# A change to a kernel

A Trainium2 kernel in raw Bass. Each change is traced through the code before it is run; then its result is given, and at the end why.

## The inputs

From the reference program:

~~~python
kernel_name = 'mk_adaln_d1_jaxref_r4_9f3fa3'
~~~

The reference program's inputs, by name, type and shape:

~~~text
L0_attn_x: float32 [1, 4096, 256]
L0_attn_mem: float32 [64, 256]
L0_attn_wq: float32 [256, 256]
L0_attn_wk: float32 [256, 256]
L0_attn_wv: float32 [256, 256]
L0_attn_wo: float32 [256, 256]
L0_attn_w1: float32 [1024, 256]
L0_attn_b1: float32 [1024]
L0_attn_w2: float32 [256, 1024]
L0_attn_b2: float32 [256]
L0_attn_lin1: float32 [256, 256]
L0_attn_lin2: float32 [256, 256]
L0_attn_alpha: float32 []
L0_attn_theta: float32 []
L0_ffn_wg: float32 [64, 256]
L0_ffn_shared_w1: float32 [1536, 256]
L0_ffn_shared_w2: float32 [256, 768]
L0_ffn_expert_w1: float32 [64, 1536, 256]
L0_ffn_expert_w2: float32 [64, 256, 768]
L0_c: float32 [1, 256]
L0_wmod: float32 [256, 1536]
~~~

## The kernel

This version passes the check below. Parts that the changes do not touch are left out, as marked.

~~~python
import math
from contextlib import ExitStack
import concourse.bass as bass
from concourse import mybir
F32 = mybir.dt.float32
F32R = mybir.dt.float32r
BF16 = mybir.dt.bfloat16
I32 = mybir.dt.int32
U32 = mybir.dt.uint32
ALU = mybir.AluOpType
ACT = mybir.ActivationFunctionType
AX = mybir.AxisListType.X
P = 128
D = 256
DC = D // P
HID = 1024
HC = HID // P
HEADS = 4
DH = D // HEADS
MEM = 64
TOKENS = 4096
TILES = TOKENS // P
CH = 512
TPC = CH // P
CHUNKS = TOKENS // CH
# ... lines 26 to 28 left out
FFN = 768
# ... lines 30 to 33 left out
ROW = D + E + 1
# ... lines 35 to 38 left out
def wait_past(engine, sem, value):
    if isinstance(value, int) and value <= 0:
        return
    engine.wait_ge(sem, value)
# ... lines 43 to 45 left out
def flat(a):
    names = "abcd"[:len(a.shape) - 1]
    return a.rearrange(f"p {' '.join(names)} -> p ({' '.join(names)})")
# ... lines 49 to 51 left out
        ins = nc.tensor.matmul(out, a, b, start=first and i == 0, stop=last and i == 2, skip_group_check=True)
# ... lines 53 to 65 left out
def inverse_sqrt(dve, done, calls, y, var, t):
    ops = [
        lambda: dve.tensor_scalar(var, var, EPS, None, ALU.add),
        lambda: dve.tensor_scalar(t.bitcast(I32), var.bitcast(I32), 1, None, ALU.logical_shift_right),
        lambda: dve.tensor_scalar(y.bitcast(I32), t.bitcast(I32), -1.0, float(0x5F3759DF), ALU.mult, ALU.add),
    ] + [
        lambda: dve.tensor_tensor(t, y, y, ALU.mult),
        lambda: dve.scalar_tensor_tensor(out=t, in0=t, scalar=-0.5, in1=var, op0=ALU.mult, op1=ALU.mult),
        lambda: dve.scalar_tensor_tensor(out=y, in0=t, scalar=1.5, in1=y, op0=ALU.add, op1=ALU.mult),
    ] * RSQRT_STEPS
    for k, op in enumerate(ops):
        op().then_inc(done, 1)
        dve.wait_ge(done, calls * RSQRT_OPS + k + 1)
def shared_buffers(nc, ctx, inner):
    def sb(where, name, shape, dt=F32):
        return where.enter_context(nc.sbuf_tensor(name, shape, dt))
    return {
        "mod": sb(ctx, "mod", [P, 6, D]),
        "ident": sb(ctx, "ident", [P, P]),
# ... lines 85 to 87 left out
        "w1T": [sb(inner, f"w1T_{part}", [P, DC, HID], F32R) for part in ("high", "low")],
        "w2T": [sb(inner, f"w2T_{part}", [P, HC, D], F32R) for part in ("high", "low")],
# ... lines 90 to 94 left out
def memory_stage(nc, T, buf, psum, S):
    with ExitStack() as ctx:
        def sb(name, shape, dt=F32):
            return ctx.enter_context(nc.sbuf_tensor("a_" + name, shape, dt))
        def split(name, shape):
            return sb(name + "_high", shape, F32R), sb(name + "_low", shape, F32R)
        w1T, w2T, mod, ident, b1c, b2c = (buf[k] for k in ("w1T", "w2T", "mod", "ident", "b1c", "b2c"))
        wqk = sb("wqk", [P, 2, DC, D])
        wv = split("wv", [P, DC, D])
        woT = sb("woT", [P, DC, D])
        w2n = split("w2n", [P, DC, HID])
        b1row = sb("b1row", [P, HID])
# ... lines 107 to 114 left out
        masks = sb("masks", [P, 4, 2 * P])
        fill = sb("fill", [P, 2, ROW])
        slot_id = sb("slot_id", [P, 2], I32)
        dW1T = sb("dW1T", [P, DC, HID])
        dW2 = sb("dW2", [P, DC, HID])
        dz_sum = sb("dz_sum", [P, HID])
        db = sb("db", [P, HC + DC])
        om, dz, zb, sg = (buf["early"][:, p * HID:(p + 1) * HID] for p in range(4))
        stats = sb("stats", [P, TILES, 6])
        moments = sb("moments", [P, TILES, 2])
        rstd = sb("rstd", [P, TILES])
        half = sb("half", [P, TILES])
        offset = sb("offset", [P, TILES])
        x_in = [sb(f"x_in{p}", [P, D]) for p in range(2)]
        xm = sb("xm", [P, D])
# ... lines 130 to 135 left out
        logit = sb("logit", [P, HEADS, 2 * P])
        peak = sb("peak", [P, HEADS])
# ... lines 138 to 141 left out
        prob = sb("prob", [P, HEADS, 2 * P])
        probT = sb("probT", [P, HEADS, 2, P])
        oT = sb("oT", [P, DC, P])
        swa = sb("swa", [P, D])
# ... lines 146 to 165 stand in the diff
            return nc.tensor.matmul(out, lhsT, rhs, start=first, stop=last, skip_group_check=True)
        LAST = TILES
        w1_again = [flat(t[:]) for t in (prob, probT)]
        w2_again = [flat(logit[:]), zb]
# ... lines 170 to 178 left out
        def known(n, least):
            return not isinstance(n, int) or n >= least
        x_rows = T["x"]
        x_chunks = T["x"].rearrange("(c t p) d -> c p t d", p=P, t=TPC)
# ... lines 183 to 210 stand in the diff
                sp.wait_ge(S("xn"), n) if known(n, 1) else sp.wait_ge(S("xm"), 1)
                sp.dma_start(x_in[p][:], x_rows[bass.ds((n + 1) * P, P), :]).then_inc(S(f"x_in{p}"), 16)
# ... lines 213 to 222 left out
            def clear_slots(i):
                part = bass.ds(i * CLEARED, CLEARED)
                for half, rows in enumerate((P, CAP_B)):
                    sp.dma_start(slots[half * P:half * P + rows, part, :],
# ... lines 227 to 233 stand in the diff
                sp.dma_start(T["out"][TOKENS + half * P:TOKENS + half * P + rows, :], fill[0:rows, half, 0:D])\
                    .then_inc(S("spare_out"), 16)
            clear_slots(0)
            with sp.Fori(1, TILES // 2 - 1) as i:
# ... lines 238 to 245 left out
            for k in range(DC):
                sp.dma_start(w1_again[k], T["w1T"][:, k, :]).then_inc(S("w1_again"), 16)
            sp.wait_ge(S("prob_exp"), LAST + 1)
            sp.wait_ge(S("h"), LAST + 1)
            sp.wait_ge(S("om"), LAST + 1)
            for k in range(DC):
                sp.dma_start(w2_again[k], T["w2n"][:, k, :]).then_inc(S("w2_again"), 16)
            keep_swaT(LAST)
            sp.wait_ge(S("slots_out"), 2 * 16 * E // CLEARED)
            sp.wait_ge(S("spare_out"), 32)
            sp.wait_ge(S("xT_out"), 16 * TILES)
# ... lines 257 to 276 stand in the diff
                pool.affine_select(out=a, in_=a, compare_op=ALU.is_ge, fill=NEG, base=0,
                                   pattern=[[-1, P]], channel_multiplier=1)
                b = masks[:, m, prev * P:(prev + 1) * P]
                pool.affine_select(out=b, in_=b, compare_op=ALU.is_gt, fill=NEG, base=0,
                                   pattern=[[1, P]], channel_multiplier=-1).then_inc(S("banded"), 1)
            pool.wait_ge(S("banded"), 4)
# ... lines 283 to 294 stand in the diff
                    .then_inc(S(name), 1)
            def sums(m):
                pool.wait_ge(S("dz"), 2 * m + 2)
                wait_past(pool, S("dz_sum"), m)
                pool.tensor_tensor(dz_sum[:], dz_sum[:], dz[:], ALU.add).then_inc(S("dz_sum"), 1)
            def body(n, q, pairs):
                pool.wait_ge(S("xm_high"), n + 1)
                wait_past(pool, S("dW_mm"), 4 * n - 8)
                pool.tensor_tensor(xms[q][1][:], xm[:], xms[q][0][:].bitcast(F32), ALU.subtract)\
# ... lines 304 to 310 stand in the diff
                                   ALU.mult).then_inc(S("prob"), 1)
                pool.wait_ge(S("sg"), n + 1)
                wait_past(pool, S("hT_mm"), 2 * n)
                wait_past(pool, S("h_low"), n)
                pool.tensor_tensor(h[:], zb[:], sg[:], ALU.mult).then_inc(S("h"), 1)
                pool.wait_ge(S("om"), n + 1)
                pool.wait_ge(S("h"), n + 1)
                pool.tensor_tensor(om[:], h[:], om[:], ALU.mult).then_inc(S("h_om"), 1)
                pool.wait_ge(S("h_om"), n + 1)
                wait_past(pool, S("dz"), 2 * n)
                pool.tensor_tensor(gp[:], om[:], sg[:], ALU.add).then_inc(S("gp"), 1)
# ... lines 322 to 335 stand in the diff
        @block.scalar
        def _(act):
# ... lines 338 to 345 stand in the diff
                wait_past(act, S("xT_out"), (n - 1) * 16)
                act.copy(flat(xT[:]), bank(6, D)).then_inc(S("xT"), 1)
                wait_past(act, S("z_mm"), 2 * n)
                act.copy(flat(xTs[0][:]), bank(6, D)).then_inc(S("xT_high"), 1)
            def normalise(n, p, loads):
                act.wait_ge(S(f"x_in{p}"), loads * 16)
                m = n - 1
                act.activation(psum[6][:, D:2 * D], x_in[p][:], ACT.Identity, scale=rstd[:, bass.ds(m, 1)],
                               bias=offset[:, bass.ds(m, 1)]).then_inc(S("xn"), 1)
            def error_high(m, pm):
                act.wait_ge(S("e"), m + 1)
                wait_past(act, S("dW_mm"), 4 * m - 4 - 4 * pm)
                act.copy(es[pm][0][:], e[:]).then_inc(S("e_high"), 1)
                act.wait_ge(S("eT_mm"), m + 1)
                wait_past(act, S("dh_mm"), 2 * m)
                act.copy(flat(eT[0][:]), bank(2, D)).then_inc(S("eT_high"), 1)
                wait_past(act, S("swaT_out"), (m - 1) * 16)
# ... lines 363 to 368 stand in the diff
                       .then_inc(S("dz_high"), 1)
            def body(n, q, pairs):
# ... lines 371 to 373 left out
                if not known(n, 1):
                    act.wait_ge(S("kv_zero"), 1)
# ... lines 376 to 381 stand in the diff
                if known(n, 1):
                    error_high(n - 1, 1 - p)
                act.wait_ge(S("xm"), n + 1)
                wait_past(act, S("dW_mm"), 4 * n - 8)
                act.copy(xms[q][0][:], xm[:]).then_inc(S("xm_high"), 1)
# ... lines 387 to 396 left out
                wait_past(act, S("gp"), n)
                act.activation(sg[:], zb[:], ACT.Sigmoid).then_inc(S("sg"), 1)
                act.activation(om[:], zb[:], ACT.Sigmoid, scale=-1.0).then_inc(S("om"), 1)
                if n is not LAST:
# ... lines 401 to 406 stand in the diff
                for g in range(2):
                    act.wait_ge(S("hT_mm"), 2 * n + g + 1)
                    wait_past(act, S("pred_mm"), n)
                    act.copy(flat(hT[0][:, 4 * g:4 * g + 4, :]), bank(3 + g)).then_inc(S("hT_high"), 1)
                if n is not LAST:
                    turned(n + 1)
                if known(n, 1):
# ... lines 414 to 430 stand in the diff
            act.wait_ge(S("rates"), 1)
            for name, pieces in (("w2", w2_again), ("w1", w1_again)):
# ... lines 433 to 435 left out
            for g in range(4):
                if g == 2:
                    for k in range(DC):
                        act.wait_ge(S("w1_new"), k + 1)
                        act.copy(w1T[0][:, k, :], dW1T[:, k, :]).then_inc(S("w_high"), 1)
                act.wait_ge(S("w2T_mm"), g + 1)
                act.copy(flat(w2T[0][:, 2 * g:2 * g + 2, :]), bank(g)).then_inc(S("w_high"), 1)
        @block.vector
# ... lines 444 to 457 stand in the diff
            dve.wait_ge(S("ones"), 1)
# ... lines 459 to 497 stand in the diff
                dve.tensor_tensor(xn, xn, mod[:, 1, :], ALU.mult).then_inc(S("xm_scaled"), 1)
                dve.wait_ge(S("xT_mm"), n)
                dve.wait_ge(S("xm_low"), n)
                dve.wait_ge(S("xm_scaled"), n)
                dve.tensor_tensor(xm[:], xn, mod[:, 0, :], ALU.add).then_inc(S("xm"), 1)
# ... lines 503 to 516 left out
            def grad_z(m):
                dve.wait_ge(S("gp"), m + 1)
                wait_past(dve, S("dz_high"), 2 * m)
                wait_past(dve, S("dz_low"), 2 * m)
                wait_past(dve, S("dz_sum"), m)
                for g in range(2):
                    dve.wait_ge(S("dh_mm"), 2 * m + g + 1)
                    dve.tensor_tensor(dz[:, g * CH:(g + 1) * CH], bank((7, 0)[g]), gp[:, g * CH:(g + 1) * CH],
                                      ALU.mult).then_inc(S("dz"), 1)
# ... lines 526 to 531 left out
            def gather_dW(b, into, banks):
                for j in range(4):
# ... lines 534 to 536 left out
                    dve.tensor_tensor(part, part, bank(banks[j]), ALU.add).then_inc(S("dW"), 1)
            def body(n, q, pairs):
                p = q % 2
                first = not known(n, 1)
                mask = n if not known(n, 2) else 2 + p
                dve.wait_ge(S("qk_high"), n + 1)
                dve.tensor_tensor(flat(qT[1][:]), bank(0, D), flat(qT[0][:]).bitcast(F32), ALU.subtract)
# ... lines 544 to 550 stand in the diff
                    wait_past(dve, S("prob_exp"), n)
                    wait_apart(dve, S("s_mm"), n + 1, S("passed_dve"))
                    ins = dve.tensor_tensor_reduce(
                        out=logit[:, s, :], in0=psum[3 + s // 2][:, (s % 2) * D:(s % 2 + 1) * D], in1=masks[:, mask, :],
                        scale=float(DH) ** -0.5, scalar=-3e38, op0=ALU.add, op1=ALU.max, accum_out=peak[:, s:s + 1])
                    if s % 2:
                        ins.then_inc(S("peak"), 1)
# ... lines 558 to 564 stand in the diff
                    wait_past(dve, S("om"), n)
                    dve.tensor_tensor(zb[:, g * CH:(g + 1) * CH], bank(5 + g), b1row[:, g * CH:(g + 1) * CH], ALU.add)\
                       .then_inc(S("zb"), 1)
                dve.wait_ge(S("prob_exp"), n + 1)
# ... lines 569 to 576 stand in the diff
                    gather_dW(n - 2, dW1T if p else dW2, (1, 2, 3, 4))
                if n is not LAST:
                    modulate(n + 1)
                if not first:
                    grad_z(n - 1)
# ... lines 582 to 587 stand in the diff
                    dve.tensor_tensor(flat(hT[1][:, 4 * g:4 * g + 4, :]), bank(3 + g),
                                      flat(hT[0][:, 4 * g:4 * g + 4, :]).bitcast(F32), ALU.subtract)\
# ... lines 590 to 592 left out
                dve.tensor_copy(flat(oT[:]), bank(5, D)).then_inc(S("oT"), 1)
                if n is not LAST:
# ... lines 595 to 600 stand in the diff
                wait_past(dve, S("e_sum"), n)
                dve.tensor_tensor(e[:], bank(7, D), b2row[:], ALU.add).then_inc(S("pred"), 1)
                dve.wait_ge(S("pred"), n + 1)
                if first:
                    dve.tensor_tensor(e[:], e[:], swa[:], ALU.subtract).then_inc(S("e_raw"), 1)
                    dve.wait_ge(S("e_raw"), 1)
                    dve.memset(e[0:P - MEM, :], 0.0).then_inc(S("e"), 1)
                else:
                    dve.tensor_tensor(e[:], e[:], swa[:], ALU.subtract).then_inc(S("e"), 1)
                dve.wait_ge(S("h_high"), n + 1)
# ... lines 611 to 616 stand in the diff
            dve.tensor_scalar(step[:], theta[:], -1.0, None, ALU.mult).then_inc(S("rates"), 1)
            gather_dW(LAST - 1, dW1T, (3, 4, 5, 6))
# ... lines 619 to 624 left out
            for k in range(DC):
                dve.wait_ge(S("w2_kept"), k + 1)
                dve.scalar_tensor_tensor(out=dW2[:, k, :], in0=dW2[:, k, :], scalar=step[:, 0:1],
                                         in1=w2_again[k], op0=ALU.mult, op1=ALU.add).then_inc(S("w2_new"), 1)
            gather_dW(LAST + 1, dW1T, (5, 6, 7, 0))
            for k in range(DC):
                dve.wait_ge(S("dW"), 4 * LAST + 6 + 2 * k)
                dve.wait_ge(S("w1_kept"), k + 1)
                dve.scalar_tensor_tensor(out=dW1T[:, k, :], in0=dW1T[:, k, :], scalar=step[:, 0:1],
                                         in1=w1_again[k], op0=ALU.mult, op1=ALU.add).then_inc(S("w1_new"), 1)
            dve.wait_ge(S("db_mm"), 1)
            dve.tensor_scalar(db[:], bank(4, HC + DC), step[:, 0:1], None, ALU.mult).then_inc(S("db"), 1)
            dve.wait_ge(S("db"), 1)
            dve.scalar_tensor_tensor(out=b1c[:], in0=b1c[:], scalar=keep[:, 0:1], in1=db[:, 0:HC],
                                     op0=ALU.mult, op1=ALU.add)
            dve.scalar_tensor_tensor(out=b2c[:], in0=b2c[:], scalar=keep[:, 0:1], in1=db[:, HC:HC + DC],
                                     op0=ALU.mult, op1=ALU.add).then_inc(S("b_new"), 1)
# ... lines 642 to 665 stand in the diff
                pe.wait_ge(S("xm"), n + 1)
                wait_past(pe, S("zb"), 2 * n)
                for k in range(DC):
                    ins = turn(psum[6][:, k * P:(k + 1) * P], xm[:, k * P:(k + 1) * P])
# ... lines 670 to 678 left out
            def backward(m):
                pe.wait_ge(S("eT_low"), m + 1)
                if not known(m, 1):
                    pe.wait_ge(S("w2n_low"), 1)
# ... lines 683 to 709 left out
            def gradient(n, q):
# ... lines 711 to 714 left out
                for j in part:
# ... lines 716 to 719 left out
                    else:
                        pe.wait_ge(S("peak"), 2 * n + j - 1)
            def hidden_layer(n, g, ks):
                for k in ks:
                    ins = mm_split(nc, bank(5 + g), cut(xTs, slice(None), k, slice(None)),
                                   cut(w1T, slice(None), k, slice(g * CH, (g + 1) * CH)), k == 0, k == DC - 1)
                if ks[-1] == DC - 1:
                    ins.then_inc(S("z_mm"), 1)
            def body(n, q, pairs):
                first = not known(n, 1)
                if first:
                    pe.wait_ge(S("wqk_in"), 16)
                pe.wait_ge(S("xT"), n + 1)
                wait_past(pe, S("dz"), 2 * n - 2)
                for j in range(4):
                    for k in range(DC):
                        ins = mm(psum[0][:, j * P:(j + 1) * P], wqk[:, j // 2, k, (j % 2) * P:(j % 2 + 1) * P],
                                 xT[:, k, :], k == 0, k == DC - 1)
                ins.then_inc(S("qk_mm"), 1)
# ... lines 739 to 752 stand in the diff
                        for b in range(2):
                            rows = slice(b * DH, (b + 1) * DH)
# ... lines 755 to 762 stand in the diff
                    backward(n - 1)
                pe.wait_ge(S("prob"), n + 1)
# ... lines 765 to 774 left out
                for g in range(2):
                    if known(n, 2):
                        pe.wait_ge(S("dW"), 4 * n - 5 + g)
                    for b in range(4):
                        ins = turn(psum[3 + g][:, b * P:(b + 1) * P], h[:, (4 * g + b) * P:(4 * g + b + 1) * P])
# ... lines 780 to 785 stand in the diff
                for c in range(DC):
                    for t in range(2):
                        for b in range(2):
                            hd = 2 * c + b
                            ins = mm(psum[5][b * DH:(b + 1) * DH, c * P:(c + 1) * P],
                                     v[:, t, hd * DH:(hd + 1) * DH], probT[:, HEAD_AT[hd], t, :], t == 0, t == 1)
# ... lines 792 to 798 stand in the diff
                    ins = mm_split(nc, bank(7, D), cut(hT, slice(None), k, slice(None)),
                                   cut(w2T, slice(None), k, slice(None)), k == 0, k == HC - 1)
# ... lines 801 to 816 left out
            for j in gradient_w1(LAST + 1, (0,), (5, 6, 7, 0)):
                if j < 2:
                    pe.wait_ge(S("dW"), 4 * LAST + j - 1)
                else:
                    pe.wait_ge(S("dz"), 2 * LAST + 2)
            pe.wait_ge(S("dz_sum"), LAST + 1)
            pe.wait_ge(S("e_sum"), LAST + 1)
# ... lines 824 to 836 left out
def token_stage(nc, T, buf, psum, S):
    with ExitStack() as ctx:
        def sb(name, shape, dt=F32):
            return ctx.enter_context(nc.sbuf_tensor("b_" + name, shape, dt))
        def split(name, shape):
            return sb(name + "_high", shape, F32R), sb(name + "_low", shape, F32R)
        w1T, w2T, mod, ident, b1c, b2c = (buf[k] for k in ("w1T", "w2T", "mod", "ident", "b1c", "b2c"))
# ... lines 844 to 847 left out
        before = sb("before", [P, P], BF16)
# ... lines 849 to 857 left out
        om = sb("om", [P, TPC, D])
# ... lines 859 to 862 left out
        stats = sb("stats", [P, TPC, 6])
        moments = sb("moments", [P, TPC, 2])
        rstd = sb("rstd", [P, TPC])
        half = sb("half", [P, TPC])
# ... lines 867 to 886 left out
        def bank(b, n=CH):
            return psum[b][:, 0:n]
        def mm(out, lhsT, rhs, first, last):
            return nc.tensor.matmul(out, lhsT, rhs, start=first, stop=last, skip_group_check=True)
# ... lines 891 to 907 left out
        base = g2
        x_rows = T["x"].rearrange("(c t p) d -> p (c t) d", p=P, t=TPC)
# ... lines 910 to 918 left out
        def _(sp):
# ... lines 920 to 927 left out
            def load(c):
                wait_past(sp, S("x2"), c)
                sp.dma_start(x[:], x_rows[:, tiles(c), :]).then_inc(S("x_in"), 16)
            def store(c):
                sp.wait_ge(S("base"), 2 * c)
# ... lines 933 to 962 left out
        def _(pool):
# ... lines 964 to 967 left out
            pool.affine_select(out=before[:], in_=before[:], compare_op=ALU.is_gt, fill=0.0, base=0,
                               pattern=[[1, P]], channel_multiplier=-1)
# ... lines 970 to 995 left out
        def _(act):
# ... lines 997 to 1008 left out
            def late_shared(c, banks):
                def high(j):
# ... lines 1011 to 1384 left out
def expert_stage(nc, T, buf, psum, S):
    with ExitStack() as ctx:
        def sb(name, shape, dt=F32):
            return ctx.enter_context(nc.sbuf_tensor("c_" + name, shape, dt))
        mod, ident = buf["mod"], buf["ident"]
        w1 = [buf["early"][:, 0:DC * 2 * FFN].rearrange("p (k f) -> p k f", k=DC), sb("w1_1", [P, DC, 2 * FFN])]
# ... lines 1391 to 1399 left out
        def mm(out, lhsT, rhs, first, last):
            return nc.tensor.matmul(out, lhsT, rhs, start=first, stop=last, skip_group_check=True)
# ... lines 1402 to 1553 left out
def kernel(**inputs):
# ... lines 1555 to 1558 left out
    def split(w):
        k, n = w.shape
        return np.ascontiguousarray(w.reshape(k // P, P, n).transpose(1, 0, 2))
# ... lines 1562 to 1588 left out
    T = {k: nc.dram_tensor("in_" + k, v.shape, mybir.dt.from_np(v.dtype), kind="ExternalInput").ap()
         for k, v in arrays.items()}
    T["out"] = nc.dram_tensor("out_rows", (TOKENS + CAP, D), F32, kind="ExternalOutput").ap()
    T["xT"] = nc.dram_tensor("xT_tiles", (TOKENS, D), F32, kind="Internal").ap()
    T["swaT"] = nc.dram_tensor("swaT_tiles", (TOKENS, D), F32, kind="Internal").ap()
    T["slots"] = nc.dram_tensor("slots", (E * CAP, ROW), F32, kind="Internal").ap()
# ... lines 1595 to 1597 left out
~~~

## The check

Each version is built for the chip and then run in the instruction-level simulator with its race detector on. The run must end, and the outputs must be finite and agree with the reference within bounds. A version can fail by a data race, a semaphore race, a deadlock, NaN or inf, wrong values, a read of memory that it has not written, or a refusal by the build. The simulator fills memory that was never written with NaN and refuses most reads of bytes that still belong to an earlier tile.

## Change 1, to the kernel above

~~~diff
--- before.py
+++ after.py
@@ -146,20 +146,23 @@
         swaT = sb("swaT", [P, DC, P])
         h = flat(buf["last_row"][:])[:, 0:HID]
         e_sum = flat(buf["last_row"][:])[:, HID:HID + D]
-        hsp = [split(f"h{p}", [P, HID]) for p in range(2)]
         gp = sb("gp", [P, HID])
         hT = split("hT", [P, HC, P])
         e = sb("e", [P, D])
         es = [split(f"e{p}", [P, D]) for p in range(2)]
         eT = split("eT", [P, DC, P])
+        with ExitStack() as at_first:
+            raw = [at_first.enter_context(nc.sbuf_tensor(f"a_raw{i}", [P, HID], F32))[:] for i in range(8)]
         dzs = [split(f"dz{p}", [P, HID]) for p in range(2)]
-        wmod = [t[:].rearrange("p a b -> p (a b)").rearrange("p (k n) -> p k n", k=DC) for t in (logit, prob)]
-        wmod.append(probT[:].rearrange("p a b c -> p (a b c)").rearrange("p (k n) -> p k n", k=DC))
+        hsp = [split(f"h{p}", [P, HID]) for p in range(2)]
+        dz_raw, h_raw = raw[2:4], raw[6:8]
+        wmod = [a.rearrange("p (k n) -> p k n", k=DC) for a in raw[0:3]]
+        MOD_BANK = (7, 0, 7)
         wv_raw = h[:, 0:DC * D].rearrange("p (k n) -> p k n", k=DC)
-        clamp = h[:, 2 * D:4 * D].rearrange("p (k n) -> p k n", k=2)
+        clamp = raw[0][:, 0:2 * D].rearrange("p (k n) -> p k n", k=2)
         cond_w = e[:].rearrange("p (k n) -> p k n", k=DC)
-        x_pre = [a[:].rearrange("p (t d) -> p t d", t=TPC) for a in (om, gp, dz, dz_sum)]
-        PRE = len(x_pre)
+        x_pre = [a.rearrange("p (t d) -> p t d", t=TPC)
+                 for a in (dz_raw[1], h_raw[0], h_raw[1], dz_sum[:], dz_raw[0], dz_raw[1], dz_raw[0], dz_raw[1])]
         def bank(b, n=CH):
             return psum[b][:, 0:n]
         def mm(out, lhsT, rhs, first, last):
@@ -183,28 +186,27 @@
         block = ctx.enter_context(nc.Block())
         @block.sync
         def _(sp):
+            def load_chunk(c):
+                sp.dma_start(x_pre[c], x_chunks[c]).then_inc(S(f"x_pre{c}"), 16)
+            sp.dma_start(x_in[0][P - MEM:P, :], T["mem"]).then_inc(S("mem_in"), 16)
+            sp.dma_start(wqk[:], T["wqkT"]).then_inc(S("wqk_in"), 16)
             sp.dma_start(cond[:], T["c"]).then_inc(S("cond_in"), 16)
-            sp.dma_start(x_in[0][P - MEM:P, :], T["mem"]).then_inc(S("mem_in"), 16)
+            sp.dma_start(wv_raw, T["wvT"]).then_inc(S("wv_in"), 16)
+            for k in range(DC):
+                sp.dma_start(dW1T[:, k, :], T["w1T"][:, k, :]).then_inc(S(f"w1_in{k}"), 16)
+            sp.dma_start(b1row[:], T["b1row"]).then_inc(S("b1row_in"), 16)
             for j in range(3):
-                sp.dma_start(wmod[j], T["wmod"][:, :, j * CH:(j + 1) * CH]).then_inc(S("wmod_in"), 16)
-            def load_chunks(chunks):
-                for c in chunks:
-                    wait_past(sp, S("stats"), c - PRE + 1)
-                    sp.dma_start(x_pre[c % PRE], x_chunks[c]).then_inc(S(f"x_pre{c}"), 16)
-            load_chunks(range(0, 3))
-            sp.dma_start(wqk[:], T["wqkT"]).then_inc(S("wqk_in"), 16)
-            sp.dma_start(wv_raw, T["wvT"]).then_inc(S("wv_in"), 16)
-            sp.dma_start(dW1T[:], T["w1T"]).then_inc(S("w1_in"), 16)
-            sp.dma_start(b1row[:], T["b1row"]).then_inc(S("b1row_in"), 16)
+                sp.dma_start(wmod[j], T["wmod"][:, :, j * CH:(j + 1) * CH]).then_inc(S(f"wmod_in{j}"), 16)
+            load_chunk(0)
+            sp.dma_start(x_in[1][:], x_rows[0:P, :]).then_inc(S("x_in1"), 16)
             sp.dma_start(dW2[:].rearrange("p k n -> p (k n)"), T["w2T"].rearrange("p k n -> p (k n)"))\
               .then_inc(S("w2T_in"), 16)
             sp.dma_start(b2row[:], T["b2row"]).then_inc(S("b1row_in"), 16)
             sp.dma_start(woT[:], T["woT"]).then_inc(S("wo_in"), 16)
-            sp.dma_start(x_in[1][:], x_rows[0:P, :]).then_inc(S("x_in1"), 16)
-            load_chunks(range(3, 5))
-            sp.wait_ge(S("w_low"), 2)
+            sp.wait_ge(S("w_low"), 3)
             sp.dma_start(dW1T[:], T["w2n"]).then_inc(S("w2n_in"), 16)
-            load_chunks(range(5, CHUNKS))
+            for c in range(1, 4):
+                load_chunk(c)
             for name, into in (("b2c", b2c), ("b1c", b1c), ("alpha", alpha), ("theta", theta)):
                 sp.dma_start(into[:], T[name]).then_inc(S("small_in"), 16)
             def step(n, p):
@@ -227,7 +229,14 @@
                                  fill[0:rows, half, :].unsqueeze(1).to_broadcast([rows, CLEARED, ROW]))\
                         .then_inc(S("slots_out"), 16)
             step(0, 0)
+            sp.wait_ge(S("mod_mm"), 3)
+            load_chunk(4)
+            sp.wait_ge(S("stats"), 1)
+            load_chunk(5)
             step(1, 1)
+            for c in (6, 7):
+                sp.wait_ge(S("stats"), c - 1)
+                load_chunk(c)
             step(2, 0)
             sp.wait_ge(S("fill"), 1)
             for half, rows in enumerate((P, CAP_B)):
@@ -257,20 +266,22 @@
             sp.wait_ge(S("swaT_out"), 16 * TILES)
         @block.gpsimd
         def _(pool):
-            pool.memset(ident[:], 0.0)
+            pool.memset(ident[:], 0.0).then_inc(S("ident_zero"), 1)
+            pool.memset(x_in[0][0:P - MEM, :], 0.0).then_inc(S("mem_zero"), 1)
+            pool.wait_ge(S("ident_zero"), 1)
+            pool.affine_select(out=ident[:], in_=ident[:], compare_op=ALU.not_equal, fill=1.0, base=0,
+                               pattern=[[-1, P]], channel_multiplier=1).then_inc(S("ident"), 1)
             pool.memset(ones[:], 1.0).then_inc(S("ones"), 1)
-            pool.memset(x_in[0][0:P - MEM, :], 0.0)
+            pool.wait_ge(S("mem_in"), 16)
+            pool.wait_ge(S("mem_zero"), 1)
+            pool.tensor_copy(xm[:], x_in[0][:]).then_inc(S("xm"), 1)
+            pool.memset(masks[:], 0.0).then_inc(S("zeroed"), 1)
             pool.memset(v[:, 1, :], 0.0)
-            pool.memset(e_sum[:], 0.0)
-            pool.memset(fill[:], 0.0)
-            pool.memset(masks[:], 0.0).then_inc(S("zeroed"), 1)
             pool.wait_ge(S("zeroed"), 1)
             for part in kT:
                 ins = pool.tensor_copy(part[:, :, 1, :], masks[:, 0, :].rearrange("p (c t) -> p c t", c=DC))
             ins.then_inc(S("kv_zero"), 1)
             pool.wait_ge(S("kv_zero"), 1)
-            pool.affine_select(out=ident[:], in_=ident[:], compare_op=ALU.not_equal, fill=1.0, base=0,
-                               pattern=[[-1, P]], channel_multiplier=1).then_inc(S("ident"), 1)
             for m, own in ((0, 0), (1, 1), (2, 0), (3, 1)):
                 prev = 1 - own
                 a = masks[:, m, own * P:(own + 1) * P]
@@ -283,12 +294,13 @@
             pool.memset(masks[:, 0, P:2 * P], NEG)
             pool.memset(masks[:, 0, 0:P - MEM], NEG)
             pool.memset(masks[:, 1, 0:P - MEM], NEG).then_inc(S("masks"), 1)
+            pool.memset(e_sum[:], 0.0)
+            pool.memset(fill[:], 0.0).then_inc(S("fill_zero"), 1)
             pool.iota(slot_id[:, 0:1], pattern=[[0, 1]], base=TOKENS, channel_multiplier=1)
             pool.iota(slot_id[:, 1:2], pattern=[[0, 1]], base=TOKENS + P, channel_multiplier=1).then_inc(S("slot_id"), 1)
             pool.wait_ge(S("slot_id"), 1)
+            pool.wait_ge(S("fill_zero"), 1)
             pool.tensor_copy(fill[:, :, D + E:ROW].bitcast(I32), slot_id[:].unsqueeze(2)).then_inc(S("fill"), 1)
-            pool.wait_ge(S("mem_in"), 16)
-            pool.tensor_copy(xm[:], x_in[0][:]).then_inc(S("xm"), 1)
             def weight_low(i, name, raw, pair):
                 pool.wait_ge(S("w_high"), i)
                 pool.tensor_tensor(flat(pair[1][:]), flat(raw[:]), flat(pair[0][:]).bitcast(F32), ALU.subtract)\
@@ -304,7 +316,7 @@
                     .then_inc(S("xm_low"), 1)
                 if known(n, 2):
                     if not known(n, 3):
-                        pool.wait_ge(S("d_zero"), 1)
+                        pool.wait_ge(S("d_zero"), 2)
                     sums(n - 2)
                 pool.wait_ge(S("prec"), n + 1)
                 pool.tensor_tensor(prob[:], prob[:], prec[:].unsqueeze(2).to_broadcast([P, HEADS, 2 * P]),
@@ -322,14 +334,15 @@
                 pool.wait_ge(S("e"), n + 1)
                 wait_past(pool, S("e_sum"), n)
                 pool.tensor_tensor(e_sum[:], e_sum[:], e[:], ALU.add).then_inc(S("e_sum"), 1)
+                if known(n, 1) and not known(n, 2):
+                    pool.wait_ge(S("stats"), 4)
+                    pool.memset(dz_sum[:], 0.0).then_inc(S("d_zero"), 1)
                 if not known(n, 1):
-                    weight_low(4, "w2n_low", dW1T, w2n)
-                    pool.memset(dz_sum[:], 0.0)
-                    pool.wait_ge(S("w2T_low"), 1)
+                    weight_low(5, "w2n_low", dW1T, w2n)
+                    pool.wait_ge(S("w_low"), 4)
                     pool.wait_ge(S("w2n_low"), 1)
                     pool.memset(dW1T[:], 0.0)
                     pool.memset(dW2[:], 0.0).then_inc(S("d_zero"), 1)
-            weight_low(3, "w2T_low", dW2, w2T)
             tiles(pool, body)
             sums(LAST - 1)
             sums(LAST)
@@ -338,8 +351,8 @@
             act.wait_ge(S("cond_in"), 16)
             act.activation(cond_s[:], cond[:], ACT.Sigmoid).then_inc(S("cond_s"), 1)
             def weight_high(name, raw, high):
-                act.wait_ge(S(name + "_in"), 16)
-                act.copy(flat(high[:]), flat(raw)).then_inc(S("w_high"), 1)
+                act.wait_ge(S(name), 16)
+                act.copy(high, raw).then_inc(S("w_high"), 1)
             def turned(n):
                 act.wait_ge(S("xT_mm"), n + 1)
                 wait_past(act, S("qk_mm"), n)
@@ -363,6 +376,10 @@
                 act.copy(flat(swaT[:]), psum[2][:, D:2 * D]).then_inc(S("swaT"), 1)
             def dz_high(m, pm):
                 wait_past(act, S("dW_mm"), 4 * m - 4 * pm)
+                if not known(m, 1):
+                    act.wait_ge(S("mod"), 1)
+                elif not known(m, 2):
+                    act.wait_ge(S("stats"), CHUNKS)
                 for g in range(2):
                     act.wait_ge(S("dz"), 2 * m + g + 1)
                     act.copy(dzs[pm][0][:, g * CH:(g + 1) * CH], dz[:, g * CH:(g + 1) * CH])\
@@ -376,6 +393,9 @@
                 act.copy(flat(qT[0][:]), bank(0, D))
                 act.copy(kT[0][:, :, p, :], psum[0][:, D:2 * D].rearrange("p (c t) -> p c t", c=DC))\
                    .then_inc(S("qk_high"), 1)
+                if not known(n, 1):
+                    for k in range(DC):
+                        weight_high(f"w1_in{k}", dW1T[:, k, :], w1T[0][:, k, :])
                 act.wait_ge(S("v_mm"), n + 1)
                 wait_past(act, S("o_mm"), n)
                 act.copy(v[:, p, :], bank(1, D)).then_inc(S("v"), 1)
@@ -401,6 +421,8 @@
                     if not known(n, 1):
                         act.wait_ge(S("offset"), 1)
                     normalise(n + 1, 1 - p, pairs + 1)
+                if not known(n, 1):
+                    weight_high("w2T_in", flat(dW2[:]), flat(w2T[0][:]))
                 act.wait_ge(S("probT_mm"), 2 * n + 2)
                 wait_past(act, S("o_mm"), n)
                 act.copy(flat(probT[:, 2:4, :, :]), bank(2)).then_inc(S("probT_hi"), 1)
@@ -414,17 +436,19 @@
                     dz_high(n - 1, 1 - p)
                 act.wait_ge(S("h"), n + 1)
                 wait_past(act, S("dW_mm"), 4 * n - 4 - 4 * p)
+                if known(n, 1) and not known(n, 2):
+                    act.wait_ge(S("stats"), 3)
                 act.copy(hsp[p][0][:], h[:]).then_inc(S("h_high"), 1)
                 act.wait_ge(S("swa_mm"), n + 1)
                 wait_past(act, S("eT_mm"), n)
                 wait_past(act, S("e"), n)
                 act.copy(swa[:], psum[7][:, D:2 * D]).then_inc(S("swa"), 1)
                 if not known(n, 1):
-                    weight_high("w2n", dW1T[:], w2n[0])
-            weight_high("wv", wv_raw, wv[0])
-            weight_high("w1", dW1T[:], w1T[0])
+                    weight_high("w2n_in", flat(dW1T[:]), flat(w2n[0][:]))
+                if known(n, 3) and not known(n, 4):
+                    act.wait_ge(S("offset"), 2)
             turned(0)
-            weight_high("w2T", dW2[:], w2T[0])
+            weight_high("wv_in", flat(wv_raw), flat(wv[0][:]))
             tiles(act, body)
             error_high(LAST, 0)
             dz_high(LAST, 0)
@@ -444,14 +468,12 @@
         def _(dve):
             def weight_low(i, raw, pair):
                 dve.wait_ge(S("w_high"), i)
-                dve.tensor_tensor(flat(pair[1][:]), flat(raw), flat(pair[0][:]).bitcast(F32), ALU.subtract)\
-                   .then_inc(S("w_low"), 1)
-            def statistics(chunks):
-                for c in chunks:
-                    dve.wait_ge(S(f"x_pre{c}"), 16)
-                    for t in range(TPC):
-                        ins = dve.bn_stats(stats[:, c * TPC + t, :], x_pre[c % PRE][:, t, :])
-                    ins.then_inc(S("stats"), 1)
+                dve.tensor_tensor(pair[1], raw, pair[0].bitcast(F32), ALU.subtract).then_inc(S("w_low"), 1)
+            def statistics(c):
+                dve.wait_ge(S(f"x_pre{c}"), 16)
+                for t in range(TPC):
+                    ins = dve.bn_stats(stats[:, c * TPC + t, :], x_pre[c][:, t, :])
+                ins.then_inc(S("stats"), 1)
             dve.wait_ge(S("cond_s"), 1)
             dve.tensor_tensor(cond_s[:], cond_s[:], cond[:], ALU.mult).then_inc(S("cond_silu"), 1)
             dve.wait_ge(S("cond_silu"), 1)
@@ -459,39 +481,36 @@
             for k in range(DC):
                 ins = dve.tensor_scalar(cond_w[:, k, :], ones[:], cond_s[:, k:k + 1], None, ALU.mult)
             ins.then_inc(S("cond_w"), 1)
-            statistics(range(0, 3))
-            weight_low(1, wv_raw, wv)
-            dve.wait_ge(S("mod_mm"), 1)
-            for j in range(3):
-                ins = dve.tensor_copy(flat(mod[:, 2 * j:2 * j + 2, :]), bank(j))
-            ins.then_inc(S("mod_copied"), 1)
-            weight_low(2, dW1T[:], w1T)
-            dve.wait_ge(S("mod_copied"), 1)
-            for j in (1, 4):
-                dve.tensor_scalar(mod[:, j, :], mod[:, j, :], 1.0, None, ALU.add)
-            for j, g in enumerate((2, 5)):
-                dve.scalar_tensor_tensor(out=clamp[:, j, :], in0=mod[:, g, :], scalar=-1.0, in1=mod[:, g, :],
-                                         op0=ALU.mult, op1=ALU.max).then_inc(S("clamped"), 1)
-                dve.wait_ge(S("clamped"), 3 * j + 1)
-                dve.tensor_scalar(clamp[:, j, :], clamp[:, j, :], 0.25, None, ALU.max)
-                dve.tensor_scalar(mod[:, g, :], mod[:, g, :], 0.0, 2.0, ALU.is_ge, ALU.mult).then_inc(S("clamped"), 1)
-                dve.wait_ge(S("clamped"), 3 * j + 2)
-                dve.scalar_tensor_tensor(out=mod[:, g, :], in0=mod[:, g, :], scalar=-1.0, in1=clamp[:, j, :],
-                                         op0=ALU.add, op1=ALU.mult).then_inc(S("clamped"), 1)
-            dve.wait_ge(S("clamped"), 6)
-            dve.memset(peak[:], 0.0).then_inc(S("mod"), 1)
-            def deviations():
-                dve.wait_ge(S("stats"), CHUNKS)
-                for t in range(TILES):
+            def modulation(j):
+                dve.wait_ge(S("mod_mm"), j + 1)
+                dve.tensor_copy(flat(mod[:, 2 * j:2 * j + 2, :]), bank(MOD_BANK[j])).then_inc(S("mod_copied"), 1)
+            def scale_of(j):
+                dve.tensor_scalar(mod[:, j, :], mod[:, j, :], 1.0, None, ALU.add).then_inc(S("mod_scale"), 1)
+            def clamps():
+                dve.wait_ge(S("mod_copied"), 3)
+                scale_of(4)
+                for j, g in enumerate((2, 5)):
+                    dve.scalar_tensor_tensor(out=clamp[:, j, :], in0=mod[:, g, :], scalar=-1.0, in1=mod[:, g, :],
+                                             op0=ALU.mult, op1=ALU.max).then_inc(S("clamped"), 1)
+                    dve.wait_ge(S("clamped"), 3 * j + 1)
+                    dve.tensor_scalar(clamp[:, j, :], clamp[:, j, :], 0.25, None, ALU.max)
+                    dve.tensor_scalar(mod[:, g, :], mod[:, g, :], 0.0, 2.0, ALU.is_ge, ALU.mult)\
+                       .then_inc(S("clamped"), 1)
+                    dve.wait_ge(S("clamped"), 3 * j + 2)
+                    dve.scalar_tensor_tensor(out=mod[:, g, :], in0=mod[:, g, :], scalar=-1.0, in1=clamp[:, j, :],
+                                             op0=ALU.add, op1=ALU.mult).then_inc(S("clamped"), 1)
+                dve.wait_ge(S("clamped"), 6)
+                dve.memset(peak[:], 0.0).then_inc(S("mod"), 1)
+            def deviations(call, chunks, seen):
+                cols = slice(chunks[0] * TPC, (chunks[-1] + 1) * TPC)
+                dve.wait_ge(S("stats"), seen)
+                for t in range(cols.start, cols.stop):
                     ins = dve.bn_aggr(moments[:, t, :], stats[:, t, :])
                 ins.then_inc(S("moments"), 1)
-                dve.wait_ge(S("moments"), 1)
-                inverse_sqrt(dve, S("rstd"), 0, rstd[:], moments[:, :, 1], half[:])
-                dve.scalar_tensor_tensor(out=offset[:], in0=moments[:, :, 0], scalar=-1.0, in1=rstd[:],
+                dve.wait_ge(S("moments"), call + 1)
+                inverse_sqrt(dve, S("rstd"), call, rstd[:, cols], moments[:, cols, 1], half[:, cols])
+                dve.scalar_tensor_tensor(out=offset[:, cols], in0=moments[:, cols, 0], scalar=-1.0, in1=rstd[:, cols],
                                          op0=ALU.mult, op1=ALU.mult).then_inc(S("offset"), 1)
-            dve.wait_ge(S("mod"), 1)
-            dve.wait_ge(S("b1row_in"), 32)
-            dve.wait_ge(S("masks"), 1)
             def modulate(n):
                 dve.wait_ge(S("xn"), n)
                 xn = psum[6][:, D:2 * D]
@@ -544,7 +563,9 @@
                 dve.tensor_tensor(kT[1][:, :, p, :], psum[0][:, D:2 * D].rearrange("p (c t) -> p c t", c=DC),
                                   kT[0][:, :, p, :].bitcast(F32), ALU.subtract).then_inc(S("qk"), 1)
                 if first:
-                    statistics(range(3, 4))
+                    for k in range(DC):
+                        weight_low(2 + k, dW1T[:, k, :], (w1T[0][:, k, :], w1T[1][:, k, :]))
+                    dve.wait_ge(S("masks"), 1)
                 else:
                     error_low(n - 1, 1 - p)
                 for s in range(HEADS):
@@ -558,7 +579,7 @@
                 dve.wait_ge(S("peak"), 2 * n + 2)
                 dve.tensor_scalar(npeak[:], peak[:], -1.0, None, ALU.mult).then_inc(S("npeak"), 1)
                 if first:
-                    statistics(range(4, 6))
+                    dve.wait_ge(S("b1row_in"), 32)
                 for g in range(2):
                     dve.wait_ge(S("z_mm"), 2 * n + g + 1)
                     wait_past(dve, S("h"), n)
@@ -569,8 +590,20 @@
                 wait_past(dve, S("prob"), n)
                 dve.reciprocal(prec[:], psums[:]).then_inc(S("prec"), 1)
                 if first:
-                    statistics(range(6, CHUNKS))
-                    deviations()
+                    statistics(0)
+                    deviations(0, (0,), 1)
+                    modulation(0)
+                    dve.wait_ge(S("mod_copied"), 1)
+                    scale_of(1)
+                    dve.wait_ge(S("mod_scale"), 1)
+                elif not known(n, 2):
+                    statistics(3)
+                    statistics(4)
+                elif not known(n, 3):
+                    statistics(6)
+                    statistics(7)
+                elif not known(n, 4):
+                    deviations(1, range(1, CHUNKS), CHUNKS)
                 if known(n, 2):
                     if not known(n, 3):
                         dve.wait_ge(S("d_zero"), 1)
@@ -582,6 +615,10 @@
                 dve.wait_ge(S("probT_mm"), 2 * n + 1)
                 wait_past(dve, S("o_mm"), n)
                 dve.tensor_copy(flat(probT[:, 0:2, :, :]), bank(1)).then_inc(S("probT_lo"), 1)
+                if first:
+                    modulation(1)
+                    modulation(2)
+                    weight_low(4, flat(dW2[:]), (flat(w2T[0][:]), flat(w2T[1][:])))
                 for g in range(2):
                     dve.wait_ge(S("hT_high"), 2 * n + g + 1)
                     wait_past(dve, S("pred_mm"), n)
@@ -595,6 +632,12 @@
                     turned_low(n + 1)
                 if not first:
                     grad_z_low(n - 1, 1 - p)
+                else:
+                    clamps()
+                    statistics(1)
+                    statistics(2)
+                if known(n, 1) and not known(n, 2):
+                    statistics(5)
                 dve.wait_ge(S("swa"), n + 1)
                 wait_past(dve, S("eT_mm"), n)
                 wait_past(dve, S("e_low"), n)
@@ -611,6 +654,7 @@
                 dve.tensor_tensor(hsp[p][1][:], h[:], hsp[p][0][:].bitcast(F32), ALU.subtract)\
                    .then_inc(S("h_low"), 1)
             turned_low(0)
+            weight_low(1, flat(wv_raw), (flat(wv[0][:]), flat(wv[1][:])))
             tiles(dve, body)
             dve.wait_ge(S("small_in"), 64)
             dve.tensor_scalar(keep[:], alpha[:], -1.0, 1.0, ALU.mult, ALU.add)
@@ -642,24 +686,26 @@
             for g in range(4):
                 if g == 2:
                     for k in range(DC):
-                        dve.wait_ge(S("w_high"), 4 + g + k + 1)
+                        dve.wait_ge(S("w_high"), 5 + g + k + 1)
                         dve.wait_ge(S("w1_new"), DC)
                         dve.tensor_tensor(w1T[1][:, k, :], dW1T[:, k, :], w1T[0][:, k, :].bitcast(F32), ALU.subtract)\
                            .then_inc(S("w_low"), 1)
-                dve.wait_ge(S("w_high"), 4 + g + 1 + (DC if g >= 2 else 0))
+                dve.wait_ge(S("w_high"), 5 + g + 1 + (DC if g >= 2 else 0))
                 dve.tensor_tensor(flat(w2T[1][:, 2 * g:2 * g + 2, :]), bank(g),
                                   flat(w2T[0][:, 2 * g:2 * g + 2, :]).bitcast(F32), ALU.subtract).then_inc(S("w_low"), 1)
             dve.wait_ge(S("b_new"), 1)
         @block.tensor
         def _(pe):
-            pe.wait_ge(S("cond_w"), 1)
-            pe.wait_ge(S("wmod_in"), 48)
-            for j in range(3):
-                for k in range(DC):
-                    ins = mm(bank(j), cond_w[:, k, :], wmod[j][:, k, :], k == 0, k == DC - 1)
-            ins.then_inc(S("mod_mm"), 1)
-            pe.wait_ge(S("mod_copied"), 1)
             pe.wait_ge(S("ident"), 1)
+            def modulations(js):
+                pe.wait_ge(S("cond_w"), 1)
+                for j in js:
+                    pe.wait_ge(S(f"wmod_in{j}"), 16)
+                    if j == 2:
+                        pe.wait_ge(S("mod_copied"), 1)
+                    for k in range(DC):
+                        ins = mm(bank(MOD_BANK[j]), cond_w[:, k, :], wmod[j][:, k, :], k == 0, k == DC - 1)
+                    ins.then_inc(S("mod_mm"), 1)
             def turn(out, src):
                 return nc.tensor.transpose(out, src, ident[:])
             def turn_x(n):
@@ -739,14 +785,15 @@
                 wait_past(pe, S("probT_lo"), n)
                 pe.wait_ge(S("xT_low"), n + 1)
                 if first:
-                    pe.wait_ge(S("w_low"), 2)
+                    pe.wait_ge(S("w_low"), 1)
                 for k in range(DC):
                     ins = mm_split(nc, bank(1, D), cut(xTs, slice(None), k, slice(None)),
                                    cut(wv, slice(None), k, slice(None)), k == 0, k == DC - 1)
                 ins.then_inc(S("v_mm"), 1)
                 if not first:
                     turn_error(n - 1)
-                hidden_layer(n, 0, (0,))
+                if not first:
+                    hidden_layer(n, 0, (0,))
                 pe.wait_ge(S("qk"), n + 1)
                 for c in range(DC):
                     for i, (left, right) in enumerate(((0, 0), (0, 1), (1, 0))):
@@ -755,8 +802,14 @@
                             ins = mm(psum[3 + b][:, c * D:(c + 1) * D], qT[left][rows, c, :], kT[right][rows, c, :, :],
                                      i == 0, i == 2)
                 ins.then_inc(S("s_mm"), 1)
-                hidden_layer(n, 0, (1,))
+                if first:
+                    pe.wait_ge(S("w_low"), 3)
+                    hidden_layer(n, 0, (0, 1))
+                else:
+                    hidden_layer(n, 0, (1,))
                 hidden_layer(n, 1, (0, 1))
+                if first:
+                    modulations((0,))
                 if known(n, 2):
                     gradient(n, q)
                 if not first:
@@ -780,6 +833,8 @@
                     ins.then_inc(S("hT_mm"), 1)
                 if n is not LAST:
                     turn_x(n + 1)
+                if first:
+                    modulations((1, 2))
                 pe.wait_ge(S("probT_lo"), n + 1)
                 pe.wait_ge(S("probT_hi"), n + 1)
                 pe.wait_ge(S("v"), n + 1)
@@ -792,7 +847,8 @@
                 ins.then_inc(S("o_mm"), 1)
                 wait_past(pe, S("dz"), 2 * n - 1)
                 if first:
-                    pe.wait_ge(S("w2T_low"), 1)
+                    pe.wait_ge(S("mod_copied"), 3)
+                    pe.wait_ge(S("w_low"), 4)
                 for k in range(HC):
                     if k % 4 == 0:
                         pe.wait_ge(S("hT_low"), 2 * n + k // 4 + 1)
~~~

### Trace

1. Hunks in order.
 - Buffers: eight `raw` tensors are allocated and released, then `dzs` and `hsp` are allocated. `wmod`, `clamp` and `x_pre` move.
 - sync: new load order, per-slice semaphores `w1_in{k}` and `wmod_in{j}`, and chunks 4 to 7 interleaved with `step`.
 - gpsimd: setup reordered with `ident_zero`, `mem_zero` and `fill_zero`; `weight_low(5,...)`; `dz_sum` zeroed in trip 1; `d_zero` reaches 2.
 - scalar: w1, w2T and w2n conversions inside trip 0; new waits on `mod`, `stats` and `offset`.
 - vector: `statistics`, `modulation`, `clamps` and `deviations` spread over trips 0 to 3; `w_high` targets shifted by one.
 - tensor: `modulations` into banks 7, 0, 7; first hidden layer delayed; waits on `w_low` 1, 3, 4 and `mod_copied` 3.

2. Address map. Each `raw` is 1024 fp32, 4 KiB. Released and refilled in the same sizes, raw0 to raw3 become dz0_high, dz0_low, dz1_high, dz1_low, and raw4 to raw7 become h0_high, h0_low, h1_high, h1_low. The space is unchanged. `wmod` is raw0 to raw2, each 2 x 512. Chunks 0 to 7 sit in raw3, raw6, raw7, dz_sum, raw2, raw3, raw2, raw3.

3. Are reused chunk slots protected? Chunk 4 overwrites wmod[2] after `mod_mm` 3, so the last reader is done. Chunk 5 overwrites chunk 0 after `stats` 1. Chunk 6 waits `stats` 5 and chunk 7 waits `stats` 6 (`c - 1`). The vector order is 0, 1, 2, 3, 4, 5, 6, 7, so 5 covers chunk 4 and 6 covers chunk 5. Closed.

4. Do the split buffers overwrite live raw data?
 - `dz_high(0, 0)` writes raw0 after `mod` 1. `clamps` issues that increment after waiting `clamped` 6, and it began with `mod_copied` 3, so wmod[0], wmod[1] and clamp are finished.
 - `dz_high(1, 1)` writes raw2 after `stats` 8. The low halves subtract the high ones, so they should come later; the exact lines of `grad_z_low` are left out.
 - `hsp[1][0]` in trip 1 waits `stats` 3, which covers chunks 1 and 2 in raw6 and raw7.
 - `hsp[0]` uses raw4 and raw5, which carry nothing.

5. `dz_sum` holds chunk 3. gpsimd waits `stats` 4 in trip 1, zeroes it and raises `d_zero` to 2. `sums(0)` in trip 2 waits 2. The vector engine waits `d_zero` 1 before gathering into dW. The first increment comes from the dW2 memset in trip 0 on the same queue, so 1 cannot be reached by the later memset first.

6. Weight counts. scalar: wv 1, w1 slices 2 and 3, w2T 4, w2n 5. vector: `weight_low(1)`, `2 + k`, then 4, giving `w_low` 4. gpsimd waits `w_high` 5. At the tail, `5 + g + 1` for g=0 is 6, the first w2T copy. For g=2, k=0 it is 8, after two copies at 6 and 7. These agree. The w2n load over `dW1T` waits `w_low` 3, and each low waited for its high, so both readers are done. The dW2 memset waits `w_low` 4.

7. `wv_raw` lies in `h`. gpsimd writes `h` after `sg` 1, which follows `zb`, `z_mm` and the tensor wait `w_low` 1. The low pass has read it. `cond_w` lies in `e`, first overwritten after `pred`, behind all three modulations. Closed.

8. PSUM banks. Modulation 0 takes bank 7 before any prediction or swa product. Modulation 1 takes bank 0 after tensor waited `qk` 1, which itself waited `qk_high`; both readers are done. Modulation 2 retakes bank 7 after `mod_copied` 1. The prediction into bank 7 waits `mod_copied` 3, and so does trip 1's qk in bank 0, by queue order. The Trainium skill's "PSUM — Partial Sum Buffer" page forbids two engines on one bank and quadrant at once; these waits keep them apart.

9. Deadlock in trip 0?
 - Vector: qk, w1 lows, scores, zb, prec, `statistics(0)`, `deviations(0)`, `modulation(0)`, `modulate(1)`, probT, `modulation(1)`, `modulation(2)`.
 - Tensor: v, scores, hidden layer, modulation 0, probT, hT, `turn_x(1)`, modulations 1 and 2, attention.
 - `modulate(1)` needs `xn` from scalar, which waits `offset` 1, already issued. `turn_x(1)` needs `xm` 2, raised before `modulation(1)`.
 - sync waits `w_low` 3 before chunks 1 to 3. The vector engine raises it before any wait on those chunks, and chunk 0 was loaded earlier. No cycle.

10. Trips 1 and 2. Vector needs chunks 3, 4 and 5; chunks 4 and 5 are issued after `step(0, 0)`, `mod_mm` 3 and `stats` 1, all from trip 0. `statistics(5)` follows `grad_z_low(0)`, whose scalar partner waits only `mod` 1. sync then issues 6 and 7 before `step(2, 0)`, and trip 2 reads them ahead of `grad_z(1)`, so `stats` 8 is reachable for `dz_high(1)`. Parts of `step` are left out; the visible waits form no cycle.

11. Normalisation coverage. Trip n calls `normalise(n + 1)` with column n. Columns 0 to 3 are chunk 0, served by `offset` 1 through trip 3. Column 4 is first read in trip 4, after scalar waits `offset` 2 at the end of trip 3. `deviations(1, ...)` covers 4 to 31, and the `rstd` count starts at RSQRT_OPS. Is trip 3 a Python integer? For a loop variable `known(n, 4)` is true and the call would vanish. The definition of `tiles` is left out. `p = q % 2` suggests q runs past 1, as in groups of four: 0 to 3 peeled, 4 to 31 looped, 32 last, which fits. sync's own loop from 3 is separate. This stays the main unseen risk.

12. gpsimd setup. `ident` waits its zeroing, `xm` waits `mem_in` and `mem_zero`, and kT copies zeros before masks change, held by `kv_zero`. The v memset precedes the copy that raises `kv_zero`. `e_sum` precedes `fill_zero`, which is waited. The vector engine waits `masks` before scores and `b1row_in` 32 before zb. Closed.

13. `peak` is now zeroed after its first use. `npeak` has been taken, and trip 1 rewrites it after `error_low(0)`, behind the vector engine's own wait on `pred`. The reduction has its own start value, -3e38, so it needs no initial memset.

14. No fault follows from the printed lines. The riskiest new access is scalar's write of dz1_high over chunk 6, closed by `act.wait_ge(S("stats"), CHUNKS)`. The remaining doubt is the peeling of trip 3. The forecast is a pass.

Verdict before the run: it passes the check (chance of passing: 76 in 100).

### Result

The version passed the check. It also gave the right result on a Trainium2 chip.

## Why change 1 passed

A near version failed with a data race:

~~~text
RaceCondition: Single-core race (core 0)
READ(a_x_in0) without proper synchronization with prior op WRITE(a_x_in0) which is Pool instruction #6, but this READ is only synchronized with Pool instructions through #5.
Prior Instruction I-199 :  PL Memset out=[dt.float32@a_x_in0_set:[[256, 64], [1, 256]]] mode=Const constant=0 
Current Instruction I-206 :  PL TensorCopy wait:S[a_mem_in]>=16 out=[dt.float32@a_xm_set:[[256, 128], [1, 256]]] in=[dt.float32@a_x_in0_set:[[256, 128], [1, 256]]]  update:S[a_xm]++1
~~~

From that version to this one:

~~~diff
--- before.py
+++ after.py
@@ -268,5 +268,5 @@
         def _(pool):
             pool.memset(ident[:], 0.0).then_inc(S("ident_zero"), 1)
-            pool.memset(x_in[0][0:P - MEM, :], 0.0)
+            pool.memset(x_in[0][0:P - MEM, :], 0.0).then_inc(S("mem_zero"), 1)
             pool.wait_ge(S("ident_zero"), 1)
             pool.affine_select(out=ident[:], in_=ident[:], compare_op=ALU.not_equal, fill=1.0, base=0,
@@ -274,4 +274,5 @@
             pool.memset(ones[:], 1.0).then_inc(S("ones"), 1)
             pool.wait_ge(S("mem_in"), 16)
+            pool.wait_ge(S("mem_zero"), 1)
             pool.tensor_copy(xm[:], x_in[0][:]).then_inc(S("xm"), 1)
             pool.memset(masks[:], 0.0).then_inc(S("zeroed"), 1)
~~~

The easiest break is the Pool setup. The mask, `slot_id` and `fill` work used to stand between `pool.memset(x_in[0][0:P - MEM, :], 0.0)` and `pool.tensor_copy(xm[:], x_in[0][:])`; the change moves the copy ahead of it. The old order was protected by `pool.wait_ge(S("zeroed"), 1)`, whose increment came from a later Pool memset, and by the waits after it. Here `.then_inc(S("mem_zero"), 1)` and `pool.wait_ge(S("mem_zero"), 1)` replace that cover.

The near version lacks exactly those two pieces. Its message names I-199, the memset of 64 partitions (Pool instruction #6), and I-206, the copy of 128, synchronised only through #5, likely the ident memset behind `ident_zero`. `mem_in` covers the DMA's 64 partitions, not the zeros. The deciding rule: a Pool read needs a wait or an explicit drain covering the earlier Pool write of the same bytes.

The Trainium skill's GPSIMD page puts the chip hazard between different cores. Both operands start at partition 0, so the same core serves each shared partition; harm from the near version is unproven (not run).

The reused slots hold too: sync waits on `mod_mm` and `stats`, scalar waits on `mod`, `stats` 3 and `CHUNKS`, and gpsimd waits on `stats` 4 before clearing `dz_sum`.

The trace in hindsight. The forecast was right. Step 12 decides the near version's point: "`xm` waits `mem_in` and `mem_zero`". Steps 3 to 5 close the slot reuse.

Step 7 is false: "first overwritten after `pred`". The instruction that increments `pred` is itself the first to overwrite `cond_w` in `e`; `mod_copied` 3 still orders it behind all three modulations.

Step 10 is false: "whose scalar partner waits only `mod` 1". `dz_high(0, 0)` also waits `dz` 1 and 2, which `grad_z(0)` raises earlier.

Step 4 on the low halves, step 10 on `step` and step 11 on the peeling rested on left-out lines. The pass supports trip 3 being peeled: otherwise `deviations(1, ...)` would be skipped and `rstd` columns 4 onward left unwritten.

To carry over. When setup is reordered on the Pool queue, list for each moved read every earlier Pool write of its bytes and find a wait or an explicit drain that covers it; a DMA semaphore for the other partitions does not.
